# A change to a kernel

A Trainium2 kernel in raw Bass. Each change is traced through the code before it is run; then its result is given, and at the end why.

## The inputs

The reference program's inputs, by name, type and shape:

~~~text
x: float32 [4, 256, 256]
ctx_1024: float32 [4, 256, 128]
g_xattn: float32 [1]
g_ffn: float32 [1]
L0_xattn_in_proj_w: float32 [256, 128]
L0_xattn_conv_w: float32 [256, 4]
L0_xattn_conv_b: float32 [256]
L0_xattn_x_proj_w: float32 [40, 256]
L0_xattn_dt_proj_w: float32 [256, 8]
L0_xattn_dt_proj_b: float32 [256]
L0_xattn_A_log: float32 [256, 16]
L0_xattn_D: float32 [256]
L0_ffn_w_gate: float32 [1024, 256]
L0_ffn_w_up: float32 [1024, 256]
L0_ffn_w_down: float32 [256, 1024]
~~~

## The kernel

This version passes the check below. Parts that the changes do not touch are left out, as marked.

~~~python
import math
from contextlib import ExitStack
import concourse.bass as bass
from concourse import mybir
F32 = mybir.dt.float32
BF16 = mybir.dt.bfloat16
ALU = mybir.AluOpType
ACT = mybir.ActivationFunctionType
AX = mybir.AxisListType
P = 128
B, L, E = 4, 256, 256
DM, DS, DR, DC = 128, 16, 8, 4
I = 1024
HALF = E // P
LC = L // P
NI = I // P
NB = 2
STEPS = DS // NB
DVE_DRIVES = 2
AHEAD = 4
RING = 4
STATES = 3
# ... lines 23 to 29 left out
class Chain:
    def __init__(self, sem, per_batch):
        self.sem, self.per_batch = sem, per_batch
    def begin(self, eng, batch):
        self.eng, self.base, self.count = eng, batch * self.per_batch, 0
        return self
    def __call__(self, ins):
        self.count += 1
        ins.then_inc(self.sem, 1)
        self.eng.wait_ge(self.sem, self.base + self.count)
    def end(self):
        assert self.count == self.per_batch, (self.count, self.per_batch)
def gated_ssm_ffn(nc, x, ctx_1024, g_xattn, g_ffn, in_proj_w, conv_w, conv_b, x_proj_w, dt_proj_w, dt_proj_b,
                  A_log, D, w_gate, w_up, w_down, ident, hadamard, out):
    stack = ExitStack()
    with stack:
        def sb(name, shape, dt=F32):
            return stack.enter_context(nc.sbuf_tensor(name, shape, dt))
        def sem(name):
            return stack.enter_context(nc.semaphore(name))
# ... lines 50 to 52 left out
        id32 = sb("id32", [P, P])
# ... lines 54 to 60 left out
        xpwT = sb("xpwT", [P, HALF, DT0 + DR])
# ... lines 62 to 83 left out
        szT = sb("szT", [P, LC, E])
        conv = sb("conv", [P, HALF, L])
        u = sb("u", [P, 3, HALF, L])
        bc3 = sb("bc3", [3 * 2 * DS, B, L], BF16)
        high = sb("high", [2 * 2 * DS, L], BF16)
        rest = sb("rest", [2 * 2 * DS, L])
# ... lines 90 to 93 left out
        spr = sb("spr", [P, HALF, L])
        spm = spa
# ... lines 96 to 104 stand in the diff
        st2 = sb("st2", [P, LC, 6])
        mv2 = sb("mv2", [P, LC, 2])
# ... lines 107 to 112 left out
        xn = sb("xn", [P, LC, E])
# ... lines 114 to 118 left out
        q = sb("q", [P, LC, E], BF16)
        qT = sb("qT", [P, HALF, L], BF16)
        wnat = sb("wnat", [P, 3, 2 * I])
# ... lines 122 to 127 stand in the diff
        wdn = sb("wdn", [P, 1])
        inter = wnat[:, 0].rearrange("p (t n) -> p t n", t=LC)
# ... lines 130 to 138 left out
        ot = sb("ot", [P, LC, E])
        BC, GP, UP = (stack.enter_context(nc.psum_tensor(n, [P, 2 * 512], F32)) for n in ("BC", "GP", "UP"))
        PB, PC = BC[:, 0:512], BC[:, 512:1024]
        PY = stack.enter_context(nc.psum_tensor("PY", [P, 512], F32))
        yg = PY[:].rearrange("p (c e) -> p c e", c=LC)
        X = stack.enter_context(nc.psum_tensor("X", [P, 512], F32))[:]
        bank4, bank5 = GP[:, 0:512], GP[:, 512:1024]
# ... lines 146 to 150 left out
        ld_consts, ld_ctx0, ld_inw, ld_taps, ld_small, ld_ctx, ld_x, ld_had, ld_gate = (
            sem(n) for n in ("ld_consts", "ld_ctx0", "ld_inw", "ld_taps", "ld_small", "ld_ctx", "ld_x", "ld_had",
                             "ld_gate"))
        ld_conv, ld_w = sem("ld_conv"), [sem(f"ld_w{i}") for i in range(3)]
        zeroed, consts, decay_zeroed = sem("zeroed"), sem("consts"), sem("decay_zeroed")
        pe_setup, act_setup, dve_setup = sem("pe_setup"), sem("act_setup"), sem("dve_setup")
        act_gate, dve_aneg, dve_consts = sem("act_gate"), sem("dve_aneg"), sem("dve_consts")
        dve_stat1, act_r1, dve_r1 = sem("dve_stat1"), sem("act_r1"), sem("dve_r1")
        wabs_done, pe_wsum, dve_winv, pool_wt, dve_wq, pe_wT, dve_wT = (
            sem(n) for n in ("wabs_done", "pe_wsum", "dve_winv", "pool_wt", "dve_wq", "pe_wT", "dve_wT"))
        act_tap, dve_conv, dve_drive = sem("act_tap"), sem("dve_conv"), sem("dve_drive")
        had_built, dve_fold, pool_fold_last = sem("had_built"), sem("dve_fold"), sem("pool_fold_last")
        pe_B, act_B, act_decay, pool_drive, dve_scan, pe_C, dve_prod, pe_acc = (
            sem(n) for n in ("pe_B", "act_B", "act_decay", "pool_drive", "dve_scan", "pe_C", "dve_prod", "pe_acc"))
        pe_xin, dve_inwk, act_conv, act_u, pe_xdbl, dve_split, act_dtlo, pe_draw = (
            sem(n) for n in ("pe_xin", "dve_inwk", "act_conv", "act_u", "pe_xdbl", "dve_split", "act_dtlo", "pe_draw"))
        act_spread, act_sp, delta_ready, du_ready, pool_zn, act_sz, pe_szT, act_szT, pe_y, dve_x2 = (
# ... lines 168 to 173 stand in the diff
            sem(n) for n in ("dve_stat2", "act_r2", "dve_q", "pe_qT", "dve_qT", "pe_gate", "pe_up", "act_sg", "dve_mul"))
        pool_fold, pe_tp, act_tp, pe_h, dve_sc, act_tq, dve_q2, pe_q2T, dve_q2T, pe_dn, dve_out = (
            sem(n) for n in ("pool_fold", "pe_tp", "act_tp", "pe_h", "dve_sc", "act_tq", "dve_q2", "pe_q2T", "dve_q2T",
                             "pe_dn", "dve_out"))
        stored = [sem(f"stored_{t}") for t in range(LC)]
        pool_front_link = Chain(sem("pool_front_link"), 4)
        dve_front_link = Chain(sem("dve_front_link"), 3)
        dve_once = sem("dve_once")
        act_r2_link = Chain(sem("act_r2_link"), 1)
        act_sp_link = Chain(sem("act_sp_link"), 1)
        pool_stage = sem("pool_stage")
        dve_split_link = Chain(sem("dve_split_link"), 1)
        dve_gs, dve_dq = sem("dve_gs"), sem("dve_dq")
        dve_ln_link = Chain(sem("dve_ln_link"), 6)
        dve_sc_link = Chain(sem("dve_sc_link"), 2)
# ... lines 189 to 194 stand in the diff
            return BC if (f, t) in ((B - 2, 1), (B - 1, 0)) else UP
        def q2_bank(f, t):
            return (bank4 if t == 0 else X) if f < B - 2 else (X if (f, t) == (B - 1, 1) else PY[:])
        def down_bank(f, t):
            return bank5 if f < B - 2 and t == 0 else q2_bank(f, t)
        def drives_before(m):
# ... lines 201 to 207 stand in the diff
            if part == 0:
                eng.wait_ge(act_sp, n + 1)
                link(ops.tensor_scalar(spm[:], spe[:], 1.0, 1.0, ALU.mult, ALU.add))
                link(ops.tensor_scalar(spm[:], spm[:], 1.0, -1.0, ALU.mult, ALU.add))
                link(ops.tensor_tensor(spm[:], spm[:], spe[:], ALU.subtract))
            if part == 1:
                eng.wait_ge(act_decay, STEPS * (n - 1))
                link(ops.tensor_tensor(spl[:], spl[:], spm[:], ALU.subtract))
                ops.tensor_tensor(delta[:, n % 2], spl[:], spr[:], ALU.add).then_inc(delta_ready, 1)
            if part == 2:
                du_of(n, eng, ops)
                link.end()
        def fold_last(t, eng, ops, cols, done):
            eng.wait_ge(dve_mul, LC * (B - 1) + t + 1)
            for i in range(FOLDS):
# ... lines 223 to 227 left out
                if i + 1 < FOLDS:
                    eng.wait_ge(done, FOLDS * t + i + 1)
        @block.sync
        def _(sp):
# ... lines 232 to 249 left out
            for b in range(B):
                for t in range(LC):
                    sp.wait_ge(dve_out, LC * b + t + 1)
# ... lines 253 to 256 left out
        def _(pe):
# ... lines 258 to 267 left out
            def setup_weights():
# ... lines 269 to 277 left out
                for k in range(DC):
                    for h in range(HALF):
                        last = nc.tensor.transpose(UP[:, E * k + P * h:E * k + P * (h + 1)], inwk[:, k, h], id32[:])
                last.then_inc(pe_setup, 1)
            def first_in_proj():
                pe.wait_ge(dve_setup, 2)
                for h in range(HALF):
                    last = nc.tensor.matmul(bank4[:, L * h:L * (h + 1)], inw0T[:, P * h:P * (h + 1)], ctxT[:, 0, :],
                                            start=True, stop=True)
                last.then_inc(pe_xin, 1)
            def setup_late():
                pe.wait_ge(ld_ctx, 16)
                pe.wait_ge(act_setup, 1)
                for b in range(1, B):
                    for c in range(LC):
                        at = (b - 1) * L + P * c
# ... lines 294 to 310 stand in the diff
                pe.wait_ge(act_high0, b + 1)
                if m >= 1:
# ... lines 313 to 315 left out
                for n in range(NB):
                    last = nc.tensor.matmul(PC[:, L * n:L * (n + 1)], row_pick(DS + NB * j + n), bc3[:, b, :],
                                            start=True, stop=True)
                last.then_inc(pe_C, 1)
            def row_pick(r):
                return sel[:, r:r + 1].to_broadcast([3 * 2 * DS, P])
            def accumulate(g):
                b, j = divmod(g, STEPS)
# ... lines 324 to 326 left out
                for h in range(HALF):
                    for n in range(NB):
                        for c in range(LC):
                            last = nc.tensor.matmul(PY[:, E * c + P * h:E * c + P * (h + 1)],
                                                    prod[:, g % RING, h, n, P * c:P * (c + 1)], id32[:],
# ... lines 332 to 334 left out
                if j == STEPS - 1:
                    pe.wait_ge(pool_diag, 1)
                    for h in range(HALF):
                        for c in range(LC):
                            last = nc.tensor.matmul(PY[:, E * c + P * h:E * c + P * (h + 1)],
# ... lines 340 to 343 left out
            def in_proj(n, halves=range(HALF)):
                if n == 1:
                    pe.wait_ge(act_setup, 4)
                    pe.wait_ge(dve_split, n)
# ... lines 348 to 354 stand in the diff
                    for d in range(DC):
                        last = nc.tensor.matmul(front_bank(n)[:, L * h + d:L * (h + 1)],
                                                inwT[:, DC - 1 - d, P * h:P * (h + 1)], ctxT[:, n, 0:L - d],
                                                start=(d == 0), stop=(d == DC - 1))
                if h == HALF - 1:
                    last.then_inc(pe_xin, 1)
            def x_dbl(n):
                pe.wait_ge(act_u, n + 1)
                if n == 0:
# ... lines 364 to 374 stand in the diff
                if n == 0:
                    pe.wait_ge(act_setup, 2)
# ... lines 377 to 382 stand in the diff
                last.then_inc(pe_draw, 1)
            def gate_T(k):
                pe.wait_ge(act_sz, k + 1)
                if k >= 1 and k + 1 < B:
                    pe.wait_ge(act_spread, k + 2)
                if k + 1 == B:
                    pe.wait_ge(dve_out, LC * (k - 2))
                for h in range(HALF):
                    for c in range(LC):
                        last = nc.tensor.transpose((bank5 if k == 0 else X)[:, E * c + P * h:E * c + P * (h + 1)],
                                                   sz[:, h, P * c:P * (c + 1)], id32[:])
                last.then_inc(pe_szT, 1)
            def tokens_T(f):
                pe.wait_ge(dve_q, f + 1)
                if f + 1 < B:
                    pe.wait_ge(act_szT, f + 2)
                else:
                    pe.wait_ge(dve_out, LC * (f - 1))
                for c in range(LC):
                    for h in range(HALF):
                        last = nc.tensor.transpose(X.bitcast(BF16)[:, L * h + P * c:L * h + P * (c + 1)],
                                                   q[:, c, P * h:P * (h + 1)], id16[:])
                last.then_inc(pe_qT, 1)
            def gate(f, t):
                pe.wait_ge(dve_qT, f + 1)
                if f == 0 and t == 0:
                    pe.wait_ge(dve_wT, 6)
                    pe.wait_ge(act_spread, 2)
                    pe.wait_ge(act_szT, 1)
                elif t == 0 and f < B - 1:
                    pe.wait_ge(dve_out, LC * (f - 1) + 1)
# ... lines 414 to 430 left out
            def inter_T(f, t):
# ... lines 432 to 439 left out
                for a in range(NI):
                    last = nc.tensor.transpose(GP[:, P * a:P * (a + 1)], src[:, t, P * a:P * (a + 1)], id32[:])
                last.then_inc(pe_tp, 1)
            def hadamard_mm(f, t):
                pe.wait_ge(act_tp, LC * f + t + 1)
# ... lines 445 to 451 stand in the diff
                elif f == B - 1:
                    pe.wait_ge(dve_mul, LC * f + 2)
                elif t == 0:
# ... lines 455 to 458 left out
                for a in range(NI):
                    if f < B - 1:
                        last = nc.tensor.matmul(dst[:, E * (a // 2):E * (a // 2 + 1)], hT[:, t, a, :],
                                                had2[:, a % 2].rearrange("p i c -> p (i c)"),
                                                start=(a % 2 == 0), stop=(a % 2 == 1))
                    else:
                        last = nc.tensor.matmul(dst[:, P * a:P * (a + 1)], hT[:, t, a, :], had2[:, 0, 0],
                                                start=True, stop=True)
                last.then_inc(pe_h, 1)
            def q2_T(f, t):
                pe.wait_ge(dve_q2, LC * f + t + 1)
                if f < B - 2 and t == 0:
# ... lines 471 to 478 stand in the diff
                    pe.wait_ge(dve_out, LC * f + t)
                else:
                    pe.wait_ge(dve_qT, B)
# ... lines 482 to 485 left out
            def down(f, t):
                pe.wait_ge(dve_q2T, LC * f + t + 1)
                for a in range(NI):
                    last = nc.tensor.matmul(down_bank(f, t)[:, 0:E], q2T[:, t, a, :], wdT[:, a, :],
                                            start=(a == 0), stop=(a == NI - 1))
                last.then_inc(pe_dn, 1)
# ... lines 492 to 495 left out
            def weight_T(i):
                m, part = divmod(i, 2)
                pe.wait_ge(dve_wq, m + 1)
                if i == 0:
                    pe.wait_ge(dve_winv, 1)
                if i >= 2:
                    pe.wait_ge(dve_wT, i - 1)
                bk = (bank7 if i % 2 == 0 else bank6).bitcast(BF16)
                for k in range(8):
                    if m < 2:
                        blk = wq[:, m].rearrange("p (a h c) -> p h a c", a=NI, h=HALF)[:, part, k, :]
                    else:
                        a, oh = 4 * part + k // 2, k % 2
                        blk = wq[:, m].rearrange("p (o a c) -> p o a c", o=HALF, a=NI)[:, oh, a, :]
                    last = nc.tensor.transpose(bk[:, P * k:P * (k + 1)], blk, id16[:])
                last.then_inc(pe_wT, 1)
# ... lines 512 to 515 left out
            x_dbl(0)
            dt_proj(0)
# ... lines 518 to 529 stand in the diff
                for s in range(STEPS):
                    g = STEPS * k + s
                    if s == 2:
                        if old:
                            inter_T(p, 1)
                        if k == 0:
                            weight_sum()
                    if s == 3:
                        if new:
                            tokens_T(f)
                    if s == 5:
                        if new:
                            gate(f, 1)
                    if s == 6:
                        if k == 0:
                            weight_T(4)
                        if old:
                            down(p, 1)
# ... lines 548 to 555 stand in the diff
                            gate_T(0)
                        if k >= 1:
                            gate_T(k)
                    if s == 2:
                        if old:
# ... lines 561 to 569 stand in the diff
                            weight_T(2)
                    if s == 6:
                        if new:
                            up(f, 1)
# ... lines 574 to 579 stand in the diff
                    if s == 2:
                        if old:
                            down(p, 0)
                        if k == 0:
                            dt_proj(1)
                    if s == 3:
                        if front:
                            in_proj(n)
                        if k == 0:
                            weight_T(0)
                    if s == 4:
                        if k == 0:
                            weight_T(1)
                        if old:
                            q2_T(p, 1)
                    if s == 5:
                        if k == 0:
                            weight_T(3)
                        if front:
                            x_dbl(n)
                    if s == 7:
                        if front:
                            dt_proj(n)
                        if new:
                            inter_T(f, 0)
            p, f = B - 2, B - 1
            hadamard_mm(p, 0)
            inter_T(p, 1)
            tokens_T(f)
# ... lines 609 to 614 left out
            down(p, 0)
# ... lines 616 to 619 left out
            down(p, 1)
# ... lines 621 to 623 left out
            down(f, 0)
            down(f, 1)
        @block.scalar
        def _(act):
            def setup_loads():
                act.dma_start(id32[:], ident).then_inc(ld_consts, 16)
                act.dma_start(cw[:], conv_w.rearrange("(h p) k -> p h k", p=P)).then_inc(ld_taps, 16)
                act.dma_start(gates[:, 0:1], g_xattn.partition_broadcast(P)).then_inc(ld_gate, 16)
                act.dma_start(gates[:, 1:2], g_ffn.partition_broadcast(P)).then_inc(ld_gate, 16)
# ... lines 633 to 653 stand in the diff
                for h in range(HALF):
                    last = nc.scalar.activation(conv[:, h, :], X[:, L * h:L * (h + 1)], ACT.Identity, bias=cb[:, h:h + 1])
                last.then_inc(act_conv, 1)
            def silu_u(n):
                if n == 1:
                    act.wait_ge(pe_xin, n + 1)
                    for h in range(HALF):
                        last = nc.scalar.activation(u[:, n, h], bank4[:, L * h:L * (h + 1)], ACT.Silu, bias=cb[:, h:h + 1])
                    last.then_inc(act_u, 1)
                else:
                    act.wait_ge(act_conv, n - 1)
                    if n >= 3:
                        act.wait_ge(du_ready, n - 2)
# ... lines 667 to 673 left out
            def high_pieces(n):
                act.wait_ge(pe_xdbl, n + 1)
                if n >= 1:
                    act.wait_ge(dve_split, n)
                nc.scalar.copy(high[:], front_bank(n)[0:2 * 2 * DS, 0:L]).then_inc(act_high, 1)
                nc.scalar.copy(bc3[4 * DS:6 * DS, n], front_bank(n)[4 * DS:6 * DS, 0:L]).then_inc(act_high0, 1)
            def dt_rows(n):
                act.wait_ge(pe_xdbl, n + 1)
                nc.scalar.copy(dtlo[DT0:DT0 + DR, :], front_bank(n)[DT0:DT0 + DR, 0:L]).then_inc(act_dtlo, 1)
            def softplus(n):
                link = act_sp_link.begin(act, n)
                act.wait_ge(pe_draw, n + 1)
                if n >= 1:
                    act.wait_ge(delta_ready, n)
                for h in range(HALF):
                    v = dt_bank(n)[:, L * h:L * (h + 1)]
                    nc.scalar.activation(spr[:, h], v, ACT.Relu, bias=dtb[:, h:h + 1])
                    last = nc.scalar.activation(spa[:, h], v, ACT.Abs, bias=dtb[:, h:h + 1])
                last.then_inc(act_spread, 1)
                act.wait_ge(act_spread, n + 1)
                link(nc.scalar.activation(spe[:], spa[:], ACT.Exp, bias=zero_c[:], scale=-1.0))
                nc.scalar.activation(spl[:], spe[:], ACT.Ln, bias=one_c[:]).then_inc(act_sp, 1)
                link.end()
# ... lines 697 to 723 left out
            def inter_out(f, t):
                act.wait_ge(pe_tp, LC * f + t + 1)
                nc.scalar.copy(hT[:, t].rearrange("p a c -> p (a c)"), GP[:]).then_inc(act_tp, 1)
# ... lines 727 to 742 left out
            for h in range(HALF):
                last = nc.scalar.activation(conv[:, h], bank4[:, L * h:L * (h + 1)], ACT.Identity, bias=cb[:, h:h + 1],
# ... lines 745 to 748 left out
            nc.scalar.copy(xpwT[:, :, 0:DT0].rearrange("p h (i k) -> p h i k", i=3),
                           xp[:, :, DR:DR + 2 * DS].unsqueeze(2).to_broadcast([P, HALF, 3, 2 * DS]))
            nc.scalar.copy(xpwT[:, :, DT0:DT0 + DR], xp[:, :, 0:DR]).then_inc(act_setup, 1)
            act.wait_ge(pe_setup, 4)
            nc.scalar.copy(dtwT[DT0:DT0 + DR, :], PB[DT0:DT0 + DR, 0:E]).then_inc(act_setup, 1)
            act.wait_ge(ld_gate, 16 * 3)
            nc.scalar.activation(tg[:], gates[:], ACT.Tanh, bias=zero_c[:]).then_inc(act_gate, 1)
            act.wait_ge(dve_conv, 2 * (DC - 1))
            nc.scalar.activation(u[:, 0], conv[:], ACT.Silu, bias=zero_c[:]).then_inc(act_u, 1)
# ... lines 758 to 763 stand in the diff
            softplus(0)
            copy_B(0)
            act.wait_ge(pe_setup, 6)
            nc.scalar.copy(ctxT[:, 1:3], PC.rearrange("p (b l) -> p b l", b=2))
            nc.scalar.copy(ctxT[:, 3], PY[:, 0:L]).then_inc(act_setup, 1)
            act.wait_ge(dve_stat1, 1)
            nc.scalar.activation(ln1[:], mv1[:, :, 1], ACT.Ln, bias=eps_c[:]).then_inc(act_r1, 1)
            act.wait_ge(act_r1, 1)
            nc.scalar.activation(r1[:], ln1[:], ACT.Exp, bias=zero_c[:], scale=-0.5).then_inc(act_r1, 1)
# ... lines 773 to 780 stand in the diff
                old, new, front = p >= 0, f >= 0, n < B
                for s in range(STEPS):
                    g = STEPS * k + s
                    if s == 0:
                        if new:
# ... lines 786 to 791 stand in the diff
                    if s == 2:
                        if k == 0:
                            dt_rows(1)
                            gate_out(0)
                        if new:
                            scale_tokens(f)
# ... lines 798 to 808 stand in the diff
                            for_silu()
                            silu_u(1)
                            silu_z(0)
                            for_exp()
                    if s == 1:
                        if old:
                            quant_down(p, 0)
                            inter_out(p, 1)
                        if k >= 1:
                            gate_out(k)
                    if s == 3:
                        if k == 0:
                            softplus(1)
# ... lines 822 to 827 stand in the diff
                            silu_gate(f, 0)
                            silu_gate(f, 1)
                        if front:
# ... lines 831 to 834 left out
                    if s == 5:
                        if front:
                            dt_rows(n)
                    if s == 7:
                        if new:
                            inter_out(f, 0)
                        if front:
                            softplus(n)
            p, f = B - 2, B - 1
            rstd2(f)
            for_silu()
            second_norm(f)
# ... lines 847 to 856 left out
        @block.gpsimd
# ... lines 858 to 871 stand in the diff
                if n >= 1:
                    pool.wait_ge(act_sz, n)
                for h in range(HALF):
                    i = HALF * n + h
                    last = nc.gpsimd.tensor_scalar(zn[:, h], xs[:, n, h], r1[:, i:i + 1], mr1[:, i:i + 1],
                                                   ALU.mult, ALU.add)
                last.then_inc(pool_zn, 1)
            def fold_tile(f, t, stage):
# ... lines 880 to 886 left out
                nc.gpsimd.tensor_tensor(dst[:, :, 0, :], src[:, :, 0, :], src[:, :, 1, :], ALU.add)
# ... lines 888 to 893 left out
            def build_hadamard():
# ... lines 895 to 898 left out
                nc.gpsimd.tensor_scalar(v[:, 3], had[:], -1.0, 1.0, ALU.mult, ALU.mult).then_inc(had_built, 1)
# ... lines 900 to 915 left out
            for k in range(B):
                p, f, n = k - 2, k - 1, k + 2
                old, new, front = p >= 0, f >= 0, n < B
                for s in range(STEPS):
# ... lines 920 to 950 left out
                    if s == 5:
                        if new:
# ... lines 953 to 955 left out
                    if s == 7:
                        if new:
# ... lines 958 to 962 left out
        def _(dve):
# ... lines 964 to 968 left out
            def newton(link, r, v, tmp):
# ... lines 970 to 986 stand in the diff
                        if d == 1:
# ... lines 988 to 990 left out
                        nc.vector.scalar_tensor_tensor(out=conv[:, h, d:L], in0=bank4[:, L * h:L * (h + 1) - d],
                                                       scalar=cw[:, h, DC - 1 - d:DC - d], in1=conv[:, h, d:L],
                                                       op0=ALU.mult, op1=ALU.add).then_inc(dve_conv, 1)
            def delta_on_vector(n):
                link = dve_front_link.begin(dve, n)
                dve.wait_ge(act_sp, n + 1)
                link(nc.vector.tensor_scalar(spm[:], spe[:], 1.0, None, ALU.add))
                link(nc.vector.scalar_tensor_tensor(out=spm[:], in0=spm[:], scalar=-1.0, in1=spe[:],
                                                    op0=ALU.add, op1=ALU.subtract))
                link(nc.vector.tensor_tensor(spl[:], spl[:], spm[:], ALU.subtract))
                nc.vector.tensor_tensor(delta[:, n], spl[:], spr[:], ALU.add).then_inc(delta_ready, 1)
                du_of(n, dve, nc.vector)
                link.end()
            def first_drive(m):
                dve.wait_ge(act_B, m + 1)
                dve.wait_ge(du_ready, 1)
                for h in range(HALF):
                    last = nc.vector.tensor_tensor(drive[:, m, h], du[:, 0, h, :].unsqueeze(1).to_broadcast([P, NB, L]),
# ... lines 1009 to 1015 stand in the diff
                nc.vector.tensor_tensor(
                    prod[:, g % RING].rearrange("p h n l -> p h (n l)"),
                    state[:, g % STATES].rearrange("p h n l -> p h (n l)"),
                    PC.unsqueeze(1).to_broadcast([P, HALF, NB * L]), ALU.mult).then_inc(dve_prod, 1)
            def split(n):
                link = dve_split_link.begin(dve, n)
                k = 2 * DS
                dve.wait_ge(act_high, n + 1)
                src = front_bank(n)
                nc.vector.tensor_tensor(bc3[0:2 * k, n], src[0:2 * k, 0:L], high[:], ALU.subtract)
                link(nc.vector.tensor_tensor(rest[k:2 * k], src[k:2 * k, 0:L], high[k:2 * k], ALU.subtract))
                nc.vector.tensor_tensor(bc3[k:2 * k, n], rest[k:2 * k], bc3[k:2 * k, n], ALU.subtract
                                        ).then_inc(dve_split, 1)
                link.end()
            def residual(f):
                dve.wait_ge(pe_y, f + 1)
                dve.wait_ge(act_szT, f + 1)
                nc.vector.tensor_tensor(yg, yg, szT[:], ALU.mult).then_inc(dve_yg, 1)
                dve.wait_ge(dve_yg, f + 1)
                nc.vector.tensor_tensor(x2[:, f % 2], yg, xs[:, f], ALU.add).then_inc(dve_x2, 1)
# ... lines 1036 to 1076 left out
            def tokens_out(f):
                dve.wait_ge(pe_qT, f + 1)
                nc.vector.tensor_scalar(qT[:], X.bitcast(BF16)[:, 0:HALF * L].rearrange("p (h l) -> p h l", h=HALF),
                                        -QB, None, ALU.max).then_inc(dve_qT, 1)
            def gate_times_up(f, t):
# ... lines 1082 to 1084 left out
                nc.vector.scalar_tensor_tensor(out=inter[:, t], in0=(GP, UP)[t][:], scalar=us[:, t:t + 1], in1=sg[:, t],
                                               op0=ALU.mult, op1=ALU.mult).then_inc(dve_mul, 1)
            def absmax2(f, t):
# ... lines 1088 to 1093 left out
                nc.vector.tensor_scalar(dq2[:, t:t + 1], a, wdn[:], None, ALU.mult).then_inc(dve_dq, 1)
# ... lines 1095 to 1102 left out
            def result(f, t):
# ... lines 1104 to 1107 left out
                nc.vector.scalar_tensor_tensor(out=ot[:, t], in0=down_bank(f, t)[:, 0:E], scalar=dq2[:, t:t + 1],
                                               in1=x2[:, f % 2, t], op0=ALU.mult, op1=ALU.add).then_inc(dve_out, 1)
# ... lines 1110 to 1141 left out
            for i in range(3):
                k = slice(2 * DS * i, 2 * DS * (i + 1))
                last = nc.vector.tensor_copy(sel[k, :], id32[k, k])
            last.then_inc(dve_consts, 1)
            dve.wait_ge(pe_setup, 1)
            nc.vector.tensor_copy(ctxT[:, 0], bank4[:, 0:L]).then_inc(dve_setup, 1)
            dve.wait_ge(pe_setup, 2)
            nc.vector.tensor_copy(inw0T, bank5[:, 0:E]).then_inc(dve_setup, 1)
            dve.wait_ge(ld_inw, 16)
            dve.wait_ge(ld_taps, 16)
            for k in range(DC):
                for h in range(HALF):
                    last = nc.vector.tensor_scalar(inwk[:, k, h], inw[:, h], cw[:, h, k:k + 1], None, ALU.mult)
# ... lines 1155 to 1159 left out
            dve.wait_ge(act_gate, 2)
            nc.vector.tensor_scalar(aneg[:], aneg[:], -1.0, None, ALU.mult).then_inc(dve_aneg, 1)
# ... lines 1162 to 1168 stand in the diff
            nc.vector.scalar_tensor_tensor(out=mr1[:], in0=mean1, scalar=-1.0, in1=r1[:],
                                           op0=ALU.mult, op1=ALU.mult).then_inc(dve_r1, 1)
            weight_abs(1)
            for k in range(B):
                p, f, n = k - 2, k - 1, k + 2
                old, new, front = p >= 0, f >= 0, n < B
                for s in range(STEPS):
                    g = STEPS * k + s
                    if s == 1:
                        if new:
                            stats2(f, dve_ln_link.begin(dve, f))
                    if s == 3:
# ... lines 1181 to 1193 stand in the diff
                    if s == 1:
                        if new:
                            second_rstd(f, dve_ln_link)
                    if s == 2:
                        if old:
                            round_down(p, 0)
                        if new:
                            token_scale(f, dve_ln_link)
                    if s == 3:
                        if k == 0:
                            weight_means()
                        if new:
                            round_tokens(f)
                        if old:
                            q2_out(p, 0)
                            absmax2(p, 1)
                    if s == 4:
                        if old:
                            result(p, 0)
# ... lines 1213 to 1219 stand in the diff
                            gate_times_up(f, 0)
                    if s == 7:
                        if k == 0:
                            weight_out(3)
                        if old:
                            result(p, 1)
                        if new:
# ... lines 1227 to 1233 stand in the diff
                        if k == 0:
                            weight_abs(2)
                    if s == 1:
                        if old:
                            absmax2(p, 0)
                    if s == 3:
                        if new:
# ... lines 1241 to 1304 left out
~~~

## The check

Each version is built for the chip and then run in the instruction-level simulator with its race detector on. The run must end, and the outputs must be finite and agree with the reference within bounds. A version can fail by a data race, a semaphore race, a deadlock, NaN or inf, wrong values, a read of memory that it has not written, or a refusal by the build. The simulator fills memory that was never written with NaN and refuses most reads of bytes that still belong to an earlier tile.

## Change 1, to the kernel above

~~~diff
--- before.py
+++ after.py
@@ -96,9 +96,11 @@
         delta = sb("delta", [P, 2, HALF, L])
         du = sb("du", [P, 2, HALF, L])
         diag = sb("diag", [P, HALF, P])
-        Bs = sb("Bs", [P, RING, NB, L])
+        Bs = sb("Bs", [P, DVE_DRIVES, NB, L])
+        BT = sb("BT", [P, 2, LC, DS])
+        duT = sb("duT", [P, 2, LC, E])
+        driveT = sb("driveT", [P, RING, LC, NB, E])
         decay = sb("decay", [P, RING, HALF, NB, L])
-        drive = sb("drive", [P, RING, HALF, NB, L])
         state = sb("state", [P, STATES, HALF, NB, L])
         prod = sb("prod", [P, RING, HALF, NB, L])
         x2 = sb("x2", [P, 2, LC, E])
@@ -122,6 +124,7 @@
         wq = sb("wq", [P, 3, 2 * I], BF16)
         wT = sb("wT", [P, 3, 2 * I], BF16)
         hT = sb("hT", [P, LC, NI, P])
+        drive = hT.rearrange("p t a c -> p (t a c)").rearrange("p (m h n l) -> p m h n l", m=DVE_DRIVES, h=HALF, n=NB)
         wsum = sb("wsum", [P, 3])
         wmean = sb("wmean", [P, 3])
         winv = sb("winv", [P, 3])
@@ -168,6 +171,8 @@
             sem(n) for n in ("act_spread", "act_sp", "delta_ready", "du_ready", "pool_zn", "act_sz", "pe_szT", "act_szT",
                              "pe_y", "dve_x2"))
         dve_yg = sem("dve_yg")
+        pe_drive, act_BT, pe_duT, act_duT = (
+            sem(n) for n in ("pe_drive", "act_BT", "pe_duT", "act_duT"))
         act_high, act_high0, pool_diag = sem("act_high"), sem("act_high0"), sem("pool_diag")
         dve_r2, act_xn, dve_ainv, act_xr = (sem(n) for n in ("dve_r2", "act_xn", "dve_ainv", "act_xr"))
         dve_stat2, act_r2, dve_q, pe_qT, dve_qT, pe_gate, pe_up, act_sg, dve_mul = (
@@ -189,6 +194,10 @@
         block = stack.enter_context(nc.Block())
         def front_bank(n):
             return bank4 if n < 2 else X
+        def BT_part(n):
+            return front_bank(n)[:, L:L + LC * DS]
+        def duT_bank(n):
+            return bank4 if n == 1 else X
         def dt_bank(n):
             return bank5 if n == 0 else front_bank(n)
         def transform_bank(f, t):
@@ -201,7 +210,7 @@
             return m - DVE_DRIVES
         def du_of(n, eng, ops):
             if n >= 2:
-                eng.wait_ge(pool_drive, drives_before(STEPS * (n - 1)))
+                eng.wait_ge(pe_duT, n - 1)
             eng.wait_ge(delta_ready, n + 1)
             ops.tensor_tensor(du[:, n % 2], delta[:, n % 2], u[:, n % 3], ALU.mult).then_inc(du_ready, 1)
         def softplus_tail(n, eng, ops, link, part):
@@ -294,17 +303,40 @@
                         last = nc.tensor.transpose((PC if at < 512 else PY)[:, at % 512:at % 512 + P], ctxs[:, b, c], id32[:])
                 last.then_inc(pe_setup, 1)
             def B_rows(m):
-                b, j = divmod(m, STEPS)
-                pe.wait_ge(dve_split, b + 1)
-                pe.wait_ge(act_high0, b + 1)
+                pe.wait_ge(dve_split, 1)
+                pe.wait_ge(act_high0, 1)
                 if m >= 1:
                     pe.wait_ge(act_B, m)
                 else:
                     pe.wait_ge(act_setup, 2)
                 for n in range(NB):
-                    last = nc.tensor.matmul(PB[:, L * n:L * (n + 1)], row_pick(NB * j + n), bc3[:, b, :],
+                    last = nc.tensor.matmul(PB[:, L * n:L * (n + 1)], row_pick(NB * m + n), bc3[:, 0, :],
                                             start=True, stop=True)
                 last.then_inc(pe_B, 1)
+            def drive_rows(m, h):
+                pe.wait_ge(pool_drive, drives_before(m + 1))
+                if m > DVE_DRIVES or h > 0:
+                    pe.wait_ge(dve_scan, HALF * m + h - 1)
+                else:
+                    pe.wait_ge(act_B, DVE_DRIVES)
+                for n in range(NB):
+                    for c in range(LC):
+                        last = nc.tensor.transpose(PB[:, L * n + P * c:L * n + P * (c + 1)],
+                                                   driveT[:, m % RING, c, n, P * h:P * (h + 1)], id32[:])
+                last.then_inc(pe_drive, 1)
+            def du_T(n):
+                pe.wait_ge(du_ready, n + 1)
+                if n == 1:
+                    pe.wait_ge(act_spread, 2)
+                elif n == 2:
+                    pe.wait_ge(act_conv, 2)
+                elif n == 3:
+                    pe.wait_ge(dve_qT, 2)
+                for h in range(HALF):
+                    for c in range(LC):
+                        last = nc.tensor.transpose(duT_bank(n)[:, E * c + P * h:E * c + P * (h + 1)],
+                                                   du[:, n % 2, h, P * c:P * (c + 1)], id32[:])
+                last.then_inc(pe_duT, 1)
             def C_rows(m):
                 b, j = divmod(m, STEPS)
                 pe.wait_ge(dve_split, b + 1)
@@ -348,7 +380,7 @@
                     pe.wait_ge(act_high0, n)
                     pe.wait_ge(act_dtlo, n)
                 elif n == 2:
-                    pass
+                    pe.wait_ge(act_duT, 1)
                 else:
                     pe.wait_ge(dve_qT, n - 2)
                 for h in halves:
@@ -364,11 +396,15 @@
                     pe.wait_ge(act_setup, 1)
                 if n >= 2:
                     pe.wait_ge(act_conv, n - 1)
-                if n >= 4:
-                    pe.wait_ge(dve_out, LC * (n - 3))
+                if n == 3:
+                    pe.wait_ge(act_duT, n)
                 for h in range(HALF):
                     last = nc.tensor.matmul(front_bank(n)[0:DT0 + DR, 0:L], xpwT[:, h, :], u[:, n % 3, h, :],
                                             start=(h == 0), stop=(h == HALF - 1))
+                for c in range(LC):
+                    for h in range(HALF):
+                        last = nc.tensor.matmul(BT_part(n)[:, DS * c:DS * (c + 1)], u[:, n % 3, h, P * c:P * (c + 1)],
+                                                xpwT[:, h, 0:DS], start=(h == 0), stop=(h == HALF - 1))
                 last.then_inc(pe_xdbl, 1)
             def dt_proj(n):
                 pe.wait_ge(act_dtlo, n + 1)
@@ -377,6 +413,7 @@
                 else:
                     pe.wait_ge(dve_split, n + 1)
                     pe.wait_ge(act_high0, n + 1)
+                    pe.wait_ge(act_BT, n + 1)
                 for h in range(HALF):
                     last = nc.tensor.matmul(dt_bank(n)[:, L * h:L * (h + 1)], dtwT[DT0:DT0 + DR, P * h:P * (h + 1)],
                                             dtlo[DT0:DT0 + DR, :], start=True, stop=True)
@@ -445,7 +482,7 @@
                 if f == t == 0:
                     pe.wait_ge(had_built, 1)
                 if (f, t) == (B - 2, 1):
-                    pe.wait_ge(act_B, B * STEPS)
+                    pe.wait_ge(dve_scan, HALF * B * STEPS)
                     pe.wait_ge(dve_prod, B * STEPS)
                 elif (f, t) == (B - 1, 0):
                     pe.wait_ge(act_tq, LC * f)
@@ -471,8 +508,8 @@
                     pe.wait_ge(act_tp, LC * f + 2)
                 elif f < B - 2:
                     pe.wait_ge(dve_qT, f + 2)
-                    if f + 4 < B:
-                        pe.wait_ge(act_conv, f + 3)
+                    if f == 0:
+                        pe.wait_ge(act_duT, 4)
                 elif (f, t) == (B - 2, 0):
                     pe.wait_ge(dve_x2, B)
                 elif (f, t) != (B - 1, 1):
@@ -518,12 +555,9 @@
             B_rows(0)
             setup_late()
             B_rows(1)
-            in_proj(1, [0])
-            B_rows(2)
-            in_proj(1, [1])
+            du_T(0)
             C_rows(0)
-            for m in range(3, AHEAD):
-                B_rows(m)
+            in_proj(1)
             for k in range(B):
                 p, f, n = k - 2, k - 1, k + 2
                 old, new, front = p >= 0, f >= 0, n < B
@@ -548,8 +582,8 @@
                     if s == 7:
                         if k == 0:
                             weight_T(5)
-                    if g + AHEAD < B * STEPS:
-                        B_rows(g + AHEAD)
+                    if DVE_DRIVES <= g + 1 < B * STEPS:
+                        drive_rows(g + 1, 1)
                     if s == 1:
                         if k == 0:
                             x_dbl(1)
@@ -561,9 +595,13 @@
                             q2_T(p, 0)
                             hadamard_mm(p, 1)
                     if s == 4:
+                        if 1 <= k < B - 1:
+                            du_T(k + 1)
                         if new:
                             gate(f, 0)
                     if s == 5:
+                        if k == 0:
+                            du_T(1)
                         if new:
                             up(f, 0)
                         if k == 0:
@@ -574,6 +612,8 @@
                     if g + 1 < B * STEPS:
                         C_rows(g + 1)
                     accumulate(g)
+                    if DVE_DRIVES <= g + 2 < B * STEPS:
+                        drive_rows(g + 2, 0)
                     if s == 0:
                         if old:
                             hadamard_mm(p, 0)
@@ -633,21 +673,27 @@
                 act.dma_start(alog[:], A_log.rearrange("(h p) n -> p h n", p=P)).then_inc(ld_gate, 16)
             def copy_B(m):
                 act.wait_ge(pe_B, m + 1)
-                if RING <= m < RING + DVE_DRIVES:
-                    act.wait_ge(dve_drive, m - RING + 1)
-                elif m >= RING:
-                    act.wait_ge(pool_drive, drives_before(m - RING + 1))
-                nc.scalar.copy(Bs[:, m % RING], PB.rearrange("p (n l) -> p n l", n=NB)).then_inc(act_B, 1)
+                nc.scalar.copy(Bs[:, m], PB.rearrange("p (n l) -> p n l", n=NB)).then_inc(act_B, 1)
             def decays(m):
                 b, j = divmod(m, STEPS)
                 act.wait_ge(delta_ready, b + 1)
                 if m >= RING:
-                    act.wait_ge(dve_scan, m - RING + 1)
+                    act.wait_ge(dve_scan, HALF * (m - RING + 1))
                 for h in range(HALF):
                     for n in range(NB):
                         last = nc.scalar.activation(decay[:, m % RING, h, n, 1:L], delta[:, b % 2, h, 1:L], ACT.Exp,
                                                     bias=zero_c[:], scale=aneg[:, h, NB * j + n:NB * j + n + 1])
                 last.then_inc(act_decay, 1)
+            def copy_BT(n):
+                act.wait_ge(pe_xdbl, n + 1)
+                if n >= 2:
+                    act.wait_ge(pool_drive, drives_before(STEPS * (n - 1)))
+                nc.scalar.copy(BT[:, n % 2], BT_part(n).rearrange("p (c k) -> p c k", c=LC)).then_inc(act_BT, 1)
+            def copy_duT(n):
+                act.wait_ge(pe_duT, n + 1)
+                if n >= 2:
+                    act.wait_ge(pool_drive, drives_before(STEPS * (n - 1)))
+                nc.scalar.copy(duT[:, n % 2], duT_bank(n).rearrange("p (c e) -> p c e", c=LC)).then_inc(act_duT, 1)
             def conv_out(n):
                 act.wait_ge(pe_xin, n + 1)
                 act.wait_ge(act_u, n)
@@ -758,6 +804,7 @@
             for_exp()
             nc.scalar.activation(aneg[:], alog[:], ACT.Exp, bias=zero_c[:]).then_inc(act_gate, 1)
             dt_rows(0)
+            copy_BT(0)
             high_pieces(0)
             act.wait_ge(pe_setup, 5)
             nc.scalar.copy(inwT[:].rearrange("p k e -> p (k e)"), UP[:]).then_inc(act_setup, 1)
@@ -773,8 +820,9 @@
             act.wait_ge(dve_aneg, 1)
             act.wait_ge(decay_zeroed, 1)
             decays(0)
+            copy_B(1)
+            copy_duT(0)
             for m in range(1, AHEAD):
-                copy_B(m)
                 decays(m)
             for k in range(B):
                 p, f, n = k - 2, k - 1, k + 2
@@ -786,6 +834,7 @@
                             rstd2(f)
                     if s == 1:
                         if k == 0:
+                            copy_BT(1)
                             high_pieces(1)
                         if new:
                             second_norm(f)
@@ -798,11 +847,14 @@
                     if s == 3:
                         if old:
                             quant_down(p, 1)
+                    if s == 6:
+                        if k == 0:
+                            copy_duT(1)
                     if s == 7:
                         if front:
+                            copy_BT(n)
                             high_pieces(n)
                     if g + AHEAD < B * STEPS:
-                        copy_B(g + AHEAD)
                         decays(g + AHEAD)
                     if s == 0:
                         if k == 0:
@@ -822,6 +874,8 @@
                         if front:
                             conv_out(n)
                     if s == 4:
+                        if 1 <= k < B - 1:
+                            copy_duT(k + 1)
                         if new or k + 1 < B:
                             for_silu()
                         if new:
@@ -858,14 +912,14 @@
         def _(pool):
             def drives(m):
                 b, j = divmod(m, STEPS)
-                pool.wait_ge(act_B, m + 1)
-                pool.wait_ge(du_ready, b + 1)
-                if m >= RING:
-                    pool.wait_ge(dve_scan, m - RING + 1)
-                for h in range(HALF):
-                    last = nc.gpsimd.tensor_tensor(
-                        drive[:, m % RING, h], du[:, b % 2, h, :].unsqueeze(1).to_broadcast([P, NB, L]),
-                        Bs[:, m % RING], ALU.mult)
+                pool.wait_ge(act_BT, b + 1)
+                pool.wait_ge(act_duT, b + 1)
+                if m >= RING + DVE_DRIVES:
+                    pool.wait_ge(pe_drive, HALF * drives_before(m - RING + 1))
+                for c in range(LC):
+                    for n in range(NB):
+                        last = nc.gpsimd.tensor_scalar(driveT[:, m % RING, c, n], duT[:, b % 2, c],
+                                                       BT[:, b % 2, c, NB * j + n:NB * j + n + 1], 1.0, ALU.mult, ALU.mult)
                 last.then_inc(pool_drive, 1)
             def norm_z(n):
                 pool.wait_ge(dve_r1, 1)
@@ -970,17 +1024,19 @@
                 link(nc.vector.scalar_tensor_tensor(out=tmp, in0=r, scalar=-0.5, in1=v, op0=ALU.mult, op1=ALU.mult))
                 link(nc.vector.tensor_tensor(tmp, tmp, r, ALU.mult))
                 return nc.vector.scalar_tensor_tensor(out=r, in0=tmp, scalar=1.5, in1=r, op0=ALU.add, op1=ALU.mult)
-            def scan(g):
+            def scan(g, h):
                 dve.wait_ge(act_decay, g + 1)
                 if g < DVE_DRIVES:
                     dve.wait_ge(dve_drive, g + 1)
+                    force = drive[:, g, h].rearrange("p n l -> p (n l)")
                 else:
-                    dve.wait_ge(pool_drive, drives_before(g + 1))
+                    dve.wait_ge(pe_drive, HALF * drives_before(g) + h + 1)
+                    force = PB
                 if g >= STATES:
                     dve.wait_ge(dve_prod, g - STATES + 1)
                 nc.vector.tensor_tensor_scan(
-                    state[:, g % STATES].rearrange("p h n l -> p (h n l)"), decay[:, g % RING].rearrange("p h n l -> p (h n l)"),
-                    drive[:, g % RING].rearrange("p h n l -> p (h n l)"), 0.0, ALU.mult, ALU.add).then_inc(dve_scan, 1)
+                    state[:, g % STATES, h].rearrange("p n l -> p (n l)"), decay[:, g % RING, h].rearrange("p n l -> p (n l)"),
+                    force, 0.0, ALU.mult, ALU.add).then_inc(dve_scan, 1)
             def first_conv():
                 for d in range(1, DC):
                     for h in range(HALF):
@@ -1009,7 +1065,7 @@
                                                    Bs[:, m], ALU.mult)
                 last.then_inc(dve_drive, 1)
             def times_C(g):
-                dve.wait_ge(dve_scan, g + 1)
+                dve.wait_ge(dve_scan, HALF * (g + 1))
                 dve.wait_ge(pe_C, g + 1)
                 if g >= RING:
                     dve.wait_ge(pe_acc, g - RING + 1)
@@ -1162,7 +1218,8 @@
             first_norm()
             delta_on_vector(0)
             first_drive(0)
-            scan(0)
+            scan(0, 0)
+            scan(0, 1)
             first_drive(1)
             dve.wait_ge(act_r1, 2)
             link_once(newton(link_once, r1[:], ve1, nt1))
@@ -1181,13 +1238,18 @@
                         if k == 0:
                             split(1)
                     if s == 4:
+                        if k == 0:
+                            delta_on_vector(1)
                         if old:
                             round_down(p, 1)
                     if s == 6:
                         if old:
                             q2_out(p, 1)
                     if g + 1 < B * STEPS:
-                        scan(g + 1)
+                        scan(g + 1, 0)
+                    times_C(g)
+                    if g + 1 < B * STEPS:
+                        scan(g + 1, 1)
                     if s == 0:
                         if 1 <= k < B - 1:
                             split(k + 1)
@@ -1213,7 +1275,6 @@
                     if s == 5:
                         if k == 0:
                             weight_out(0)
-                            delta_on_vector(1)
                             weight_round(1)
                     if s == 6:
                         if new:
@@ -1227,7 +1288,6 @@
                             gate_times_up(f, 1)
                         if k == 0:
                             weight_out(5)
-                    times_C(g)
                     if s == 0:
                         if new:
                             residual(f)
~~~

### Trace

1. Hunks in order.
- Buffers: Bs shrinks to DVE_DRIVES=2 slots; BT, duT, driveT are new; drive becomes a view of hT.
- Semaphores pe_drive, act_BT, pe_duT, act_duT are new; helpers BT_part and duT_bank are new.
- du_of waits pe_duT instead of pool_drive.
- PE: B_rows covers batch 0 only; drive_rows writes PB; du_T writes bank4 or X; x_dbl also writes BT_part; waits change in in_proj, x_dbl, dt_proj, hadamard_mm and q2_T.
- ACT: copy_B shrinks; copy_BT and copy_duT are new.
- Pool: drives uses tensor_scalar on the transposed layout.
- DVE: scan splits by h, times_C sits between the halves, delta_on_vector(1) moves to k=0, s=4.

2. Space. Per partition, Bs loses 2·2·256·4 = 4096 B, and drive loses 4·2·2·256·4 = 16384 B. BT adds 2·2·16·4 = 256 B, duT adds 2·2·256·4 = 4096 B, driveT adds 4·2·2·256·4 = 16384 B. The net is +256 B. The total cannot be formed from the printed lines. The view of hT holds 2·8·128 = 2048 elements against 2·2·2·256 = 2048, so the shapes match.

3. Does drive in hT collide with inter_out? drive is written by first_drive(0) and first_drive(1) and read by scan(0,·), scan(1,·). hT is first written by `inter_out(f, 0)` at k=1, s=7, after pe_tp, which needs inter from dve_mul, itself after those scans on the DVE queue. pe_tp therefore follows them through gate_times_up, whose in-order DVE completion comes later. Closed.

4. New operands. x_dbl's BT product has lhsT u[:, n%3, h, 128 columns] (K=128 channels) and rhs xpwT[:, h, 0:16], giving 128 tokens by 16 columns. xpwT's first 3 groups hold 2·DS entries each, B first, so 0:DS is B. Columns 256 to 287 lie in the bank. The bank also holds the x_dbl result in 0:L, and each group starts with start=True. The first group is already complete, so clearing its bits loses nothing. Within c, h=0 starts and h=1 accumulates at once. Legal.

5. Pool drives: tensor_scalar(driveT[:, slot, c, n], duT[:, b%2, c] [P,256], BT column [P,1], 1.0, mult, mult). All SBUF; the two-op form with one pointer and one immediate also occurs in the Pool code as `-1.0, 1.0`. Channel e of duT is E*c+P*h+..., and drive_rows transposes columns P*h to P*(h+1) into PB[:, L*n+P*c], so PB is (n,l). That matches state[:, g, h] as (n l). Closed.

6. The scan over (n l) keeps the reset where decay column 0 is zeroed (`1:L` only written, decay_zeroed awaited). The first element of each n row thus restarts; halves split at h boundaries, so 0.0 as initial suits. `force = PB` is PSUM and fp32 with decay in SBUF: one PSUM tensor input, legal.

7. drive_rows order. m=2,h=0 comes after accumulate(0), g=0: waits pool_drive ≥ drives_before(3)=1, and act_B ≥ 2, so copy_B(1) has read PB. Then pe_drive=1. At g=1, drive_rows(2,1) waits dve_scan ≥ 2·2+1−1 = 4, i.e. scan(0,0..1) and scan(1,0..1).
For h=1 it must follow scan(2,0), which reads PB and is the fifth scan. The count 4 would be too small there; recount: scans before (2,1) are 0,0;0,1;1,0;1,1;2,0, so five.

8. Recheck that count: HALF*m + h − 1 with m=2,h=1 gives 4. That means scan(1,1) done, but scan(2,0) may not be done. But does dve_scan start at zero with one increment per half? `then_inc(dve_scan, 1)` in scan, yes, called for (0,0), (0,1) and later; decays waits HALF*(m−RING+1), consistent with two per step. Is the h=1 transpose therefore free to overwrite PB before scan(2,0) reads it?

9. Is anything else ordering it? PE at the end of g=0 issues drive_rows(2,0). At g=1, s=1, the printed lines put `drive_rows(g + 1, 1)` next, before C_rows(2) and before accumulate(1). accumulate(1) is where dve_prod for times_C(1) could follow scan(2,0), and that is later on PE. The pool_drive wait asks only ≥ 1, met already. So nothing printed orders the h=1 transposes after scan(2,0). Step 7's count stands: five is needed, four is asked.

10. A middle trip: drive_rows(3,0), after accumulate(1), waits dve_scan ≥ 2·3+0−1 = 5, i.e. through scan(2,0). The reader of the bank's present contents is scan(2,1), the sixth. DVE issues scan(2,0), times_C(1), scan(2,1). accumulate(1) presumably orders PE after times_C(1) only (its wait lines are left out); scan(2,1) comes after times_C(1), so PE may write PB while scan(2,1) reads it. The last trip, m=31, h=1, asks 62 where scan(31,0) is the 63rd. The shortfall is the same everywhere.

11. What the clash is: PB is BC[:, 0:512], one full 2 KiB bank, and the scan reads all 512 columns on all partitions. The Trainium skill's PSUM page says a TensorE write and a VectorE read on one bank and quadrant at once is a collision, with no arbitration. scan(2,0) starts when pe_drive reaches 1; the PE's next transposes into the same bank can start at dve_scan 4, which scan(2,0) itself also follows on DVE. The two are directly concurrent.

12. Could a hang come earlier? PE: B_rows(1) needs act_B 1, from copy_B(0). du_T(0) needs du_ready 1 from delta_on_vector(0), before first_drive(0). copy_B(1) then copy_duT(0) on ACT follow pe_B 2 and pe_duT 1. C_rows(0) and in_proj(1) wait on act_setup and others that ACT reaches before those copies, and on `dve_split` 1 from DVE. Pool drives(2) needs act_BT 1 and act_duT 1. scan(1,0), times_C(0) and accumulate(0) need only pe_C and dve_drive. So g=1 is reached without a cycle in the printed lines.

13. Remaining places, briefly.
- driveT reuse: drives(6) waits pe_drive ≥ HALF·drives_before(3) = 2, both halves of m=2. That matches.
- duT reuse: copy_duT(2) waits pool_drive ≥ drives_before(8) = 6, all of batch 0. That matches.
- du reuse: du_of(2) waits pe_duT ≥ 1. That matches.
- BT_part in the bank is guarded before dt_proj by act_BT n+1.
- delta_on_vector(1) at s=4 needs softplus(1), which ACT issues at s=3 after dt_proj(1) at s=2; no cycle appears there.
- scan(g,h) waits pe_drive ≥ 2·(g−2)+h+1: for g=2, h=0 that is 1. Correct.

14. Forecast: the one fault found is the `HALF * m + h - 1` wait, one short of the scan that still reads PB. It is first met with drive_rows(2,1) against scan(2,0), and no line orders them. The overwrite could also give wrong values, but the race detector should meet the unordered write and read of that bank first. A data race on PB is expected.

Verdict before the run: it fails with a data race (chance of passing: 4 in 100).

### Result

The version failed with a data race.

~~~text
PsumBankConflict: PSUM bank conflict (core 0): DVE READ(BC) and the earlier PE WRITE(BC) both use PSUM bank 0, partitions 0-31, and nothing orders them: the earlier instruction is PE instruction #68 and engine DVE is only synchronized with PE instructions through #64.
Prior Instruction I-188 :  PE Matmult out=[dt.float32@BC_set+384:[[1024, 128], [1, 128]]] in=[dt.float32@id32_set:[[128, 128], [1, 128]], dt.float32@driveT_set+2944:[[4096, 128], [1, 128]]] start_tensor_calc=True stop_tensor_calc=True is_transpose=True tile_size=(128, 128) tile_position=(0, 0)  update:S[pe_drive]++1
Current Instruction I-2485 : DVE TensorScalarPtr wait:S[pe_drive]>=1 out=[dt.float32@state_set+2048:[[3072, 128], [1, 512]]] in=[dt.float32@decay_set+2048:[[4096, 128], [1, 512]], 0, dt.float32@BC_set:[[1024, 128], [1, 512]]] op0=AluOpType.mult reverse0=False op1=AluOpType.add reverse1=False apply_transpose=False is_tensor_scalar_addr=False is_scalar_tensor_tensor=True is_tensor_tensor_scan=True negate_second_output=False  update:S[dve_scan]++1
~~~

## Trying a fix

Steps 8 to 10 found it: `pe_drive` 1 starts the DVE read of `BC`, while PE #68, drive_rows(2, 1), needs four scans, not five. The wait must be `HALF * m + h`. The second scan must also follow the side work for which the PE waits before `drive_rows(g + 1, 1)`.

~~~diff
--- before.py
+++ after.py
@@ -317,5 +317,5 @@
                 pe.wait_ge(pool_drive, drives_before(m + 1))
                 if m > DVE_DRIVES or h > 0:
-                    pe.wait_ge(dve_scan, HALF * m + h - 1)
+                    pe.wait_ge(dve_scan, HALF * m + h)
                 else:
                     pe.wait_ge(act_B, DVE_DRIVES)
@@ -1232,4 +1232,6 @@
                 for s in range(STEPS):
                     g = STEPS * k + s
+                    if g >= 1:
+                        scan(g, 1)
                     if s == 1:
                         if new:
@@ -1249,6 +1251,4 @@
                         scan(g + 1, 0)
                     times_C(g)
-                    if g + 1 < B * STEPS:
-                        scan(g + 1, 1)
                     if s == 0:
                         if 1 <= k < B - 1:
~~~

Each transpose now follows the scan that reads PB's contents. With the second scan at the next iteration's head, `tokens_T(f)`, `down(p, 0)` and `dt_proj(n)` no longer wait in a cycle for `round_tokens(f)`, `q2_out(p, 0)` and `split(k + 1)`, which stood behind a scan whose transpose the PE issues later. Left-out Pool, DVE and accumulate lines may hide another cycle or race. A pass is somewhat more likely than not. Chance of passing: 62 in 100.

The patched version passed the check.

The pass confirms the set of patches; no hunk ran alone, so the count and the cycle are not proven separately, and the patched version was not run on a chip. It cures the fault: the wait now counts the scan that reads PB, and the second scan of a step stands after the side work on the DVE queue. "needs four scans, not five" is reversed: five are needed, four asked. "Each transpose" overlooks (2, 0), which follows `copy_B(1)`. The `round_tokens` and `q2_out` cycles rest on left-out bodies.

## Why change 1 failed

The deciding rule is in the Trainium skill's PSUM page: a TensorE write at the same time as a VectorE read of one bank and quadrant raises a collision and can return wrong data. The fault is real on a chip, where the scan could also read operands already overwritten. Before the change the scan read `drive` in SBUF, and `B_rows` waited for `act_B`, m, before it reused PB.

The trace in hindsight. The forecast was right. Steps 7 to 9 decided it.

Step 5 is false: the Pool form "with one pointer and one immediate" does not occur as `-1.0, 1.0`, which is two immediates.
Step 10, "The shortfall is the same everywhere", overlooks (2, 0), which takes the `act_B` branch and is safe; 59 of 60 calls are short.
Step 12, "need only pe_C and dve_drive", omits `act_decay`.

Step 10's accumulate(1) order rested on left-out lines.

Step 12 stopped its hang search at g=1. Later, dt_proj(2) at k=0, s=7 waits for `dve_split` 3; split(2) follows scan(9, 1) on DVE, which needs drive_rows(9, 1), issued after dt_proj(2) on PE. That is a cycle in the printed code. No run stopped at it, and the patched version breaks it: split(2) there follows scan(9, 0), whose transposes the PE issues before dt_proj(2).

To carry over. When work is split into parts that share one buffer, such as a scan in halves over one PSUM bank, recount the semaphore for the last reader before each overwrite, with the first real numbers. Then check whether each in-order queue issues the new producer before any wait that depends on its consumer.
